# A change to a kernel

A Trainium2 kernel in raw Bass. Each change is traced through the code before it is run; then its result is given, and at the end why.

## The inputs

From the reference program:

~~~python
kernel_name = 'mk_vit_tower_cls_d1_tok_img768_r4_e47f2f'
~~~

The reference program's inputs, by name, type and shape:

~~~text
x: float32 [8, 3, 64, 64]
cls_tok: float32 [1, 1, 192]
L0_tok_W0: float32 [64, 48]
L0_tok_b0: float32 [64]
L0_tok_W1: float32 [64, 192]
L0_tok_b1: float32 [64]
L0_tok_W2: float32 [64, 768]
L0_tok_b2: float32 [64]
L0_tok_Wf: float32 [192, 192]
L0_tok_bf: float32 [192]
L0_tok_idx0: int32 [4096]
L0_tok_idx1: int32 [1024]
L0_tok_idx2: int32 [256]
L0_attn_A_real: float32 [192, 64]
L0_attn_A_imag: float32 [192, 64]
L0_attn_B_mat: float32 [192, 64]
L0_attn_C_mat: float32 [192, 64]
L0_attn_log_delta: float32 [192]
L0_ffn_w_fc: float32 [192, 6144]
L0_ffn_w_proj: float32 [6144, 192]
L0_ffn_w_gate: float32 [192, 8]
~~~

## The kernel

This version passes the check below. Parts that the changes do not touch are left out, as marked.

~~~python
import numpy as np
from contextlib import ExitStack
import concourse.bass as bass
from concourse import mybir
F32 = mybir.dt.float32
BF16 = mybir.dt.bfloat16
F16 = mybir.dt.float16
I32 = mybir.dt.int32
U32 = mybir.dt.uint32
ALU = mybir.AluOpType
ACT = mybir.ActivationFunctionType
AX = mybir.AxisListType
P = 128
B, CH, IMG = 8, 3, 64
D = 192
EMB = 64
GP = 16
# ... lines 18 to 20 left out
NS = 64
# ... lines 22 to 27 left out
assert ROW2 + 16 == P
# ... lines 29 to 31 left out
H, NE = 768, 8
HT = H // P
TILES = 2 * B + 1
ROWS = B * L
NBLK = (2 * ROWS + NE * (P - 1)) // P
XW = D + NE
WC = 1024
# ... lines 39 to 49 stand in the diff
TWO_PI = 6.2831845
LOWEST = -3.0e38
assert NBLK == 40 and NBLK % 8 == 0
HALF_ROWS = 1024
assert ROWS - HALF_ROWS < 2048
XS_RING, O_RING = 5, 6
_WIDTHS = [("ident", P), ("ltri", P), ("iota_s", P), ("iota_b", NBLK), ("off", 6), ("ids", 2 * TILES),
           ("valid", TILES), ("ew", NE), ("eidx", NE), ("sgn", B * TA), ("cmask", CG), ("regroup", P), ("row0", B), ("half0", B), ("ones", B), ("strips", B), ("row_no", 2), ("steps", TB), ("lead", 2)]
COL = {}
# ... lines 59 to 63 left out
def shape_constants():
# ... lines 65 to 68 left out
    put("ident", np.eye(P))
    put("ltri", p[:, None] < p[None, :])
    put("iota_s", p[None, :])
    put("iota_b", np.arange(NBLK)[None, :])
    low = (p < NS)[:, None]
    put("off", np.where(low, [[0.25, 0.25, 0.5, 0.25, 0.0, 0.25]], [[0.0, 0.5, 0.75, 0.25, 0.0, 0.0]]))
    rows = np.zeros((P, TILES), np.int64)
    valid = np.ones((P, TILES))
# ... lines 77 to 93 left out
    put("row0", (p == 0)[:, None] * np.ones((1, B)))
    put("half0", (p < NS)[:, None] * np.ones((1, B)))
    put("ones", np.ones((1, B)))
    put("steps", np.arange(TB)[None, :])
    put("lead", TWO_PI * np.where(low, [[0.25, 0.5]], [[0.5, 0.75]]))
# ... lines 99 to 109 left out
    for at, n in ((0, 64), (ROW2, 16)):
# ... lines 111 to 121 left out
    def inc(self, ins):
        ins.then_inc(self.s, 1)
        self.n += 1
# ... lines 125 to 129 left out
def bc(ap, axis, n):
    v = ap.unsqueeze(axis)
    shape = list(v.shape)
    shape[axis] = n
    return v.broadcast_to(shape)
def vit_layer(nc, t, out):
    with ExitStack() as ctx:
        def sb(name, shape, dt=F32):
            return ctx.enter_context(nc.sbuf_tensor(name, shape, dt))
        def sem(name):
            return ctx.enter_context(nc.semaphore(name))
        x_rows = nc.dram_tensor("x_rows", [ROWS, XW], F32, kind="Internal").ap()
        out_rows = out.rearrange("b l d -> (b l) d")
        cst = sb("cst", [P, NCONST])
        C = {n: cst[:, a:b] for n, (a, b) in COL.items()}
        ident = C["ident"]
# ... lines 146 to 177 left out
        ident16 = sb("ident16", [P, P], F16)
        ohb16 = sb("ohb16", [P, TILES + 1, NE], BF16)
        ltri16 = sb("ltri16", [P, P], BF16)
        ones16 = sb("ones16", [P, P], BF16)
# ... lines 182 to 184 left out
        blk_f = sb("blk_f", [P, 2 * TILES], F16)
        slt_f = sb("slt_f", [P, 2 * TILES], F16)
        blk_t = sb("blk_t", [P, 2 * TILES])
        blk_e = sb("blk_e", [P, NBLK])
        blk_ei = sb("blk_ei", [P, NBLK], I32)
        idx_f = sb("idx_f", [P, NBLK])
        idx = sb("idx", [P, NBLK], I32)
        blk_si = sb("blk_si", [P, NBLK], I32)
        blk_units = sb("blk_units", [P, NBLK], I32)
        late = sb("late", [P, NBLK])
        gsel = sb("gsel", [P, 2, NE])
        gate = sb("gate", [P, XS_RING])
        pick_consts = stats[:, :, :].rearrange("p k n -> p (k n)").bitcast(F16)
        ids16 = pick_consts[:, 0:2 * TILES]
        wsc_i = wsc[:, :].bitcast(I32)
        w_scale, fc_back, h_scale, out_back = wsc[:, 9:11], wsc[:, 11:12], wsc[:, 12:13], wsc[:, 13:14]
        def view(base, at, shape):
            n = int(np.prod(shape[1:]))
            v = base[0:shape[0], at:at + n]
            names = "abcd"[:len(shape) - 1]
            if len(names) > 1:
                v = v.rearrange(f"p ({' '.join(names)}) -> p {' '.join(names)}",
                                **{c: s for c, s in zip(names[1:], shape[2:])})
            return v, at + n
        u, _ = view(uroom, 0, [P, 2, B, D])
        h, _ = view(hroom, 0, [P, 2, B, D])
        byb1, at = view(hroom, B * D, [P, B, 8, 12])
        byb0, at = view(hroom, at, [P, 2, B, GP * CH])
        assert at <= 2 * B * D
        w2, _ = view(uroom, 0, [48, GP, EMB])
        wroom = sb("wroom", [P, 2 * N_FC + N_PJ])
        fc16 = wroom[:, 0:2 * N_FC].bitcast(F16)
        pj16 = wroom[:, 2 * N_FC:].bitcast(F16)
        ytab, at = view(wroom, 0, [P, 2, D, TB])
        ye, at = view(wroom, at, [P, D, TB])
        kd, at = view(wroom, at, [P, NG // 4, TA])
        kt_sb, at = view(wroom, at, [P, NG // 4, 2, 16])
        pick2, at = view(wroom, at, [P, 2, 2 * P])
        assert at <= N_FC
        fwd_k, at = view(wroom, N_FC, [P, 2, NFFT])
        t2, at = view(wroom, at, [48, 2, B, P])
        xe_ab, at = view(wroom, at, [P, 2, XP, D])
        assert at <= 2 * N_FC
        xtab, at = view(wroom, 2 * N_FC, [P, TA, D])
        xe_cd, at = view(wroom, at, [P, 2, XP, D])
        assert at <= 2 * N_FC + NE * HT * D
        xe = [xe_ab[:, 0], xe_ab[:, 1], xe_cd[:, 0], xe_cd[:, 1]]
        LAST_AT = 2 * P + 8
        SROOM = 15936
        sroom = sb("sroom", [P, SROOM])
        sm, at = view(sroom, 0, [P, 14, D])
        ssm, at = view(sroom, at, [P, 5, D])
        trig1, at = view(sroom, at, [P, 3, D])
        scr_f, at = view(sroom, at, [P, XP * D])
        px2, at = view(sroom, at, [P, 2, B * 48])
        raw1, at = view(sroom, at, [P, 8, B * 12])
        raw0, at = view(sroom, at, [P, 2, GP * B * 3])
        t1, at = view(sroom, at, [96, B, P])
        y1t, at = view(sroom, at, [EMB, B, 64])
        y2t, at = view(sroom, at, [EMB, B, P - ROW0])
        zt, at = view(sroom, at, [P, B, D])
        tok, at = view(sroom, at, [P, B, L])
        wf0, at = view(sroom, at, [EMB + 1, D])
        z_shared, at = view(sroom, at, [P, D])
        cls_row, at = view(sroom, at, [1, D])
        assert at <= SROOM, at
        yhat, at = view(sroom, 0, [P, KT, B, D])
# ... lines 252 to 260 stand in the diff
        x_last, at = view(sroom, at, [B, D])
        o_sb, _ = view(sroom, prod_at + 6144, [P, O_RING, D])
        unit_ab, at = view(sroom, at, [P, 2 * H])
        k0u, at = view(sroom, at, [B, 2, D])
        assert at <= SROOM, at
        xr_f, at = view(sroom, prod_at, [P, TILES * XW])
        xr = xr_f.rearrange("p (k w) -> p k w", w=XW)
        xr16 = xr_f.bitcast(F16).rearrange("p (k w) -> p k w", w=2 * XW)
        assert at <= prod_at + TILES * XW
        ohs_f, at = view(sroom, 0, [P, TILES * P])
        ohs = ohs_f.bitcast(F16).rearrange("p (n s k) -> p n s k", n=2, k=TILES)
        ohb_f, at = view(sroom, at, [P, TILES * NBLK])
        ohb = ohb_f.bitcast(F16).rearrange("p (n s k) -> p n s k", n=2, k=TILES)
        mvb_f, at = view(sroom, at, [P, TILES * NBLK])
        mvb = mvb_f.bitcast(F16).rearrange("p (n s k) -> p n s k", n=2, k=TILES)
        iota_f, _ = view(sroom, prod_at + 6144, [P, TILES * P // 2])
        iota16 = iota_f.bitcast(F16).rearrange("p (s k) -> p s k", k=TILES)
        picks_end = at
        gsel_e, at = view(sroom, picks_end, [P, NBLK, NE])
        ge_t, at = view(sroom, at, [P, NBLK, NE])
        xs_f, at = view(sroom, at, [P, XS_RING * XW])
        xs = xs_f.rearrange("p (k w) -> p k w", w=XW)
        xs16 = xs_f.bitcast(F16).rearrange("p (k w) -> p k w", w=2 * XW)
        assert at <= prod_at
        hs, at = view(sroom, 0, [P, 2, H])
        x3_f, at = view(sroom, at, [P, 3 * P])
        x3 = x3_f.bitcast(F16).rearrange("p (k w) -> p k w", k=2)
        hh_f, at = view(sroom, at, [P, H])
        hh = hh_f.bitcast(F16).rearrange("p (k w) -> p k w", k=2)
        hl_f, at = view(sroom, at, [P, H])
        hl = hl_f.bitcast(F16).rearrange("p (k w) -> p k w", k=2)
        assert at <= picks_end
# ... lines 293 to 295 left out
        def unit_buffer(n):
            room, kind = UNIT_ROOM[n // 3], n % 3
            if room == 0:
                return unit_ab[:, kind * H:(kind + 1) * H] if kind < 2 else stage_flat[:, 0:HT * D]
            base = uroom if room == 1 else hroom
            return base[:, kind * H:(kind + 1) * H] if kind < 2 else base[:, 2 * H:2 * H + HT * D]
        def unit_parts(n):
            e, kind = n // 3, n % 3
            if kind < 2:
                at = 2 * N_FC * kind + e * H
# ... lines 306 to 311 stand in the diff
            return 16 * (1 + (n % 3 == 1)) * sum(UNIT_ROOM[e] == UNIT_ROOM[n // 3] for e in range(n // 3 + 1))
        def x_tiles(c):
            if c == B // 2:
                return x_last[:, :], xr16[0:B, 2 * B, :]
            return (xp[:, c % 2].rearrange("p (l b) w -> p l b w", l=2),
# ... lines 317 to 320 left out
        ps = ctx.enter_context(nc.psum_tensor("ps", [P, 8, 512], F32))
        pf = ps[:, :, :].rearrange("p k n -> p (k n)")
        x3_ps = ps[:, 4, 0:3 * P // 2].bitcast(F16)
        pick2_ready, px2_in, id2_in = sem("pick2_ready"), sem("px2_in"), sem("id2_in")
        id1_in, id0_in = sem("id1_in"), sem("id0_in")
        ssm_in, const_in, tokw_in = sem("ssm_in"), sem("const_in"), sem("tokw_in")
        four_in, bound_taken = sem("four_in"), sem("bound_taken")
        trace_ready, squares_ps, squares_sb, nmr_ready = (sem("trace_ready"), sem("squares_ps"), sem("squares_sb"),
                                                          sem("nmr_ready"))
        expert_here = sem("expert_here")
# ... lines 331 to 337 stand in the diff
        byb1_ready, byb0_ready = sem("byb1_ready"), sem("byb0_ready")
        raw0_in = [sem("raw0a_in"), sem("raw0b_in")]
        vec_own = sem("vec_own")
        edge_zero = sem("edge_zero")
        abs_ready, e_ready, w_ready, ln_ready = sem("abs_ready"), sem("e_ready"), sem("w_ready"), sem("ln_ready")
# ... lines 343 to 360 left out
        y_ps, h2_ready, x_ready = sem("y_ps"), sem("h2_ready"), sem("x_ready")
# ... lines 362 to 364 left out
        strip_ps, strip_sb, lg_ready = sem("strip_ps"), sem("strip_sb"), sem("lg_ready")
# ... lines 366 to 371 left out
        base_out, x_out = sem("base_out"), sem("x_out")
        xs_clear, start_ready = sem("xs_clear"), sem("start_ready")
        landed, turn_taken = sem("landed"), sem("turn_taken")
        row_in = [sem(f"row_in{i}") for i in range(O_RING)]
        xs_in = [sem(f"xs_in{i}") for i in range(XS_RING)]
# ... lines 377 to 382 left out
        ROOTS = ["half"] + [("first", c) for c in range(B // 2)] + ["last"] + [("both", c) for c in range(B // 2)] + ["last"]
# ... lines 384 to 387 left out
        def root_tiles(a, n):
            if ROOTS[n] == "half":
# ... lines 390 to 392 left out
            part, c = ROOTS[n]
            if part == "first":
# ... lines 395 to 397 left out
        marks = {}
        @block.sync
        def _(sp):
            sp.dma_start(id1[:, :], t["id1"]).then_inc(id1_in, 16)
            sp.dma_start(id0[:, :], t["id0"]).then_inc(id0_in, 16)
            for n, name in enumerate(("a_real", "a_imag", "b_mat", "c_mat")):
                for half in range(2):
                    sp.dma_start(ssm[NS * half:NS * half + NS, n, :], t[name]).then_inc(rates_in if n < 2 else ssm_in, 16)
# ... lines 406 to 421 left out
            for rows in (slice(0, ROW0), slice(ROW2, P)):
# ... lines 423 to 435 left out
            def unit_loads_of(e, kinds=range(3)):
                at = e * H
                for n in [3 * e + kind for kind in kinds]:
                    before = [m for m in range(e) if UNIT_ROOM[m] == UNIT_ROOM[e]]
                    if before:
                        sp.wait_ge(piece_low, 3 * before[-1] + n % 3 + 1)
                    if n % 3 == 0:
                        sp.dma_start(unit_buffer(n), t["w_fc"][0:P, at:at + H]).then_inc(unit_in(n), 16)
                    elif n % 3 == 1:
                        for k in range(2):
                            sp.dma_start(unit_buffer(n)[D2 * k:D2 * k + D2], t["w_fc"][P:D, at:at + H]).then_inc(unit_in(n), 16)
                    else:
                        sp.dma_start(unit_buffer(n), t["w_proj"][:, e * HT * D:(e + 1) * HT * D]).then_inc(unit_in(n), 16)
            sp.wait_ge(bound_taken, 2 * BOUND_PIECES)
            sp.wait_ge(h_sb, 9)
            unit_loads_of(0)
            unit_loads_of(1)
            sp.wait_ge(uhat_ps, B)
            unit_loads_of(2)
            sp.wait_ge(h2_ready, B)
            sp.wait_ge(h2last_ready, 1)
# ... lines 457 to 473 stand in the diff
                sp.wait_ge(row_in[i % O_RING], 16 * (i // O_RING + 1))
                sp.sem_inc(landed, 1)
        @block.gpsimd
        def _(pool):
            nc.gpsimd.memset(y2t[:, :, :], 0.0).then_inc(edge_zero, 1)
# ... lines 479 to 486 left out
            for half in range(2):
                for g in range(GP):
                    nc.gpsimd.indirect_dma_start(
                        raw0[:, half, g * B * 3:(g + 1) * B * 3], None, t["px0"], bass.IndirectOffsetOnAxis(
                            ap=id0[:, half * GP + g:half * GP + g + 1].bitcast(U32), axis=0)).then_inc(raw0_in[half], 16)
# ... lines 492 to 509 left out
            def gather(i):
                r = i % XS_RING
                nc.gpsimd.indirect_dma_start(xs[:, r, :], None, x_rows, bass.IndirectOffsetOnAxis(
                    ap=idx[:, i:i + 1].bitcast(U32), axis=0), bounds_check=ROWS - 1,
                    oob_is_err=False).then_inc(xs_in[r], 16)
            def scatter(i):
                pool.wait_ge(landed, pool.value_load(blk_si[0:1, i:i + 1], min_val=1, max_val=NBLK + 1))
# ... lines 517 to 522 left out
            pool.wait_ge(xs_clear, 1)
            pool.wait_ge(x_out, 48)
            for i in range(XS_RING):
                gather(i)
            pool.wait_ge(start_ready, 1)
            for i in range(NBLK):
                scatter(i)
                if i + XS_RING < NBLK:
                    pool.wait_ge(gate_seen, 2 * i + 2)
                    gather(i + XS_RING)
            pool.wait_ge(landed, NBLK + 1)
        @block.scalar
        def _(act):
# ... lines 536 to 540 left out
            nc.scalar.activation(sm[:, 1], sm[:, 0], ACT.Exp, scale=-1.0).then_inc(e_ready, 1)
# ... lines 542 to 545 left out
            nc.scalar.activation(sm[:, 12], rate, ACT.Exp, scale=float(NT)).then_inc(env1_ready, 1)
            for b in range(TB):
                ins = nc.scalar.activation(ye[:, :, b], rate, ACT.Exp, scale=float(b))
            ins.then_inc(yenv_ready, 1)
            def xenvelopes():
                for a in range(TA):
                    ins = nc.scalar.activation(xtab[:, a], rate, ACT.Exp, scale=float(TB * a))
                    if a % XP == XP - 1:
                        ins.then_inc(xenv_ready, 1)
            def xsines(k):
                act.wait_ge(xfrac_ready, k + 1)
                nc.scalar.activation(xe[k], xe[k], ACT.Sin, scale=TWO_PI).then_inc(xsin_ready, 1)
            def xturns(k):
                for a in range(XP):
                    ins = nc.scalar.activation(xe[k][:, a], turn, ACT.Identity, scale=float(TB * (k * XP + a)),
                                               bias=C["off"][:, 0:1])
                ins.then_inc(xturn_ready, 1)
            def level1_patches():
                act.wait_ge(raw1_in, 16 * 8)
                nc.scalar.activation(byb1, raw1.rearrange("p g (b c) -> p b g c", b=B),
                                     ACT.Copy).then_inc(byb1_ready, 1)
            def level2():
# ... lines 568 to 573 left out
                nc.scalar.activation(t1.rearrange("p b s -> p (b s)"), pf[0:96, 2048:3072], ACT.Copy).then_inc(t1_sb, 1)
# ... lines 575 to 578 left out
            def level12_fused():
                act.wait_ge(z_ps, 1)
                nc.scalar.activation(zt[0:ROW0].rearrange("p (g b) d -> p g (b d)", b=2), ps[0:ROW0, 0:4, 0:2 * D],
                                     ACT.Copy).then_inc(z_sb, 1)
            def by_image(half):
                act.wait_ge(raw0_in[half], 16 * GP)
                nc.scalar.activation(byb0[:, half].rearrange("p b (g c) -> p b g c", g=GP),
                                     raw0[:, half].rearrange("p (g b c) -> p b g c", g=GP, b=B),
                                     ACT.Copy).then_inc(byb0_ready, 1)
            def turned(half, b0, b1):
                act.wait_ge(t0_ps, 1 + half + b0 // 2)
                at = 256 * b0 if half else 2048
                nc.scalar.activation(tok[ROW0:ROW2, b0:b1, 1 + P * half:1 + P * half + P],
                                     pf[ROW0:ROW2, at:at + (b1 - b0) * P].rearrange("p (b s) -> p b s", b=b1 - b0),
                                     ACT.Copy).then_inc(t0_sb, 1)
            def last_column():
                act.wait_ge(t0_sb, 1 + B // 2)
                nc.scalar.activation(last_col[ROW0:ROW2, :, :].rearrange("p b c -> p (b c)")[:, 0:B * B:B + 1],
                                     tok[ROW0:ROW2, :, NT], ACT.Copy).then_inc(last_ready, 1)
            def khat_inputs():
                act.wait_ge(kt_ps, 1)
                nc.scalar.activation(kt_sb.rearrange("p g b c -> p (g b c)"), ps[:, 6, 0:2 * D],
                                     ACT.Copy).then_inc(kt_ready, 1)
            def khat_copies():
                act.wait_ge(khat_ps, 1)
                nc.scalar.activation(khat[:, :, :].rearrange("p (x y) d -> p x (y d)", x=2), ps[:, 4:6, 0:2 * D], ACT.Copy)
                nc.scalar.activation(k0[:, :, :].rearrange("p k d -> p (k d)"), ps[0:B, 6, 0:2 * D],
                                     ACT.Copy).then_inc(khat_ready, 1)
            def fused(half):
                for c in range(4):
                    act.wait_ge(h_ps, 4 * half + c + 1)
                    ins = nc.scalar.activation(h[:, half, 2 * c:2 * c + 2, :].rearrange("p b d -> p (b d)"),
                                               ps[:, c, 0:2 * D], ACT.Copy)
                    ins.then_inc(h_sb if half else h_copied, 1)
                if half == 0:
                    act.wait_ge(h_copied, B // 2)
                    nc.scalar.activation(h[0:1, 0], bc(cls_row[:, :], 1, B), ACT.Copy).then_inc(h_sb, 4)
# ... lines 616 to 620 left out
            nc.scalar.activation(t2.rearrange("p q b s -> p (q b s)"), pf[0:48, 0:2048], ACT.Copy).then_inc(t2_sb, 1)
# ... lines 622 to 625 left out
            nc.scalar.activation(trig1[:, :], trig1[:, :], ACT.Sin, scale=TWO_PI).then_inc(sin1_ready, 1)
            for k in range(2):
                act.wait_ge(yfrac_ready, k + 1)
                nc.scalar.activation(ytab[:, k], ytab[:, k], ACT.Sin, scale=-TWO_PI, bias=C["lead"][:, k:k + 1]).then_inc(ysin_ready, 1)
# ... lines 630 to 646 left out
            def high_parts(*units):
                for n in units:
                    act.wait_ge(unit_in(n), unit_loads(n))
                    high, _, scale = unit_parts(n)
                    nc.scalar.activation(high, unit_buffer(n), ACT.Copy, scale=scale).then_inc(piece_high, 1)
            def first_norm(c):
                act.wait_ge(nmr_ready, c)
                for lt in range(2):
                    for b in (2 * c, 2 * c + 1):
                        j = 8 * lt + b
                        ins = nc.scalar.activation(u[:, lt, b], h[:, lt, b], ACT.Identity, scale=rstd[:, j:j + 1],
                                                   bias=nmr[:, j:j + 1])
                ins.then_inc(u_ready, 1)
            def second_norm(c):
# ... lines 661 to 663 left out
                for lt in range(2):
                    for m in range(2):
                        j = 8 * lt + 2 * c + m
                        nc.scalar.activation(xp[:, c % 2, 2 * lt + m, :], h[:, lt, 2 * c + m], ACT.Identity,
                                             scale=rstd[:, j:j + 1], bias=nmr[:, j:j + 1]).then_inc(x_ready, 1)
                x_high(c)
            def x_high(k):
                if k < B // 2:
                    act.wait_ge(x_ready, 4 * k + 4)
# ... lines 673 to 675 left out
                nc.scalar.activation(parts[..., 0:D], whole, ACT.Copy).then_inc(xhigh_ready, 1)
            def x_turned(c):
                act.wait_ge(xt_ps, c + 1)
                nc.scalar.activation(xt[:, 0, :], ps[:, x_bank(c), :], ACT.Copy)
                nc.scalar.activation(xt[0:D2, 1, :], ps[0:D2, x_bank(c) + 1, :], ACT.Copy).then_inc(xt_sb, 1)
            def strips(c):
                act.wait_ge(strip_ps, c + 1)
                nc.scalar.activation(lgt, ps[:, x_bank(c), 0:P], ACT.Copy).then_inc(strip_sb, 1)
            first_norm(1)
            act.wait_ge(u00_ps, 1)
            nc.scalar.activation(k0u[:, 1], ps[0:B, 5, 0:D], ACT.Copy).then_inc(u00_ready, 1)
            first_norm(2)
            act.wait_ge(h_ps, B + 1)
            nc.scalar.activation(h_last[:, :], ps[0:B, 7, LAST_AT:LAST_AT + D], ACT.Copy).then_inc(h_sb, 1)
            first_norm(3)
            act.wait_ge(scale_ready, 1)
            high_parts(0, 1, 2)
# ... lines 693 to 696 left out
            high_parts(3, 4, 5)
# ... lines 698 to 701 left out
            nc.scalar.activation(last_parts, ps[:, 2, 0:D], ACT.Copy).then_inc(parts_sb, 1)
            x_turned(2)
            second_norm(3)
            strips(2)
            x_turned(3)
            act.wait_ge(xt_ps, B // 2 + 1)
            nc.scalar.activation(xt_last[:, 0], ps[:, 2, 0:B], ACT.Copy)
# ... lines 709 to 720 stand in the diff
                                     ACT.Gelu_apprx_tanh, scale=fc_back).then_inc(hs_ready, 1)
                high_parts(*units_beside(i)[0:1])
                act.wait_ge(ht_ps, i + 1)
                nc.scalar.activation(hh[:, par].rearrange("p (k n) -> p k n", k=2), ps[:, 2:4, 0:H // 2], ACT.Copy, scale=h_scale).then_inc(hh_ready, 1)
                high_parts(*units_beside(i)[1:2])
            for i in range(NBLK):
                gelu(i, i % 2)
        @block.vector
        def _(dve):
            own = Chain(dve, vec_own)
# ... lines 731 to 762 left out
            def whole_turns(bank, n, m):
                return pf[:, 512 * bank:512 * bank + n * m].rearrange("p (a b) -> p a b", b=m)
            def turns(dst, steps, offset):
                return own.inc(v.tensor_scalar(dst, turn, float(steps), C["off"][:, offset:offset + 1], ALU.mult, ALU.add))
# ... lines 767 to 769 left out
            own.inc(v.tensor_scalar(pick2[:, 0], scr_f[:, 0:2 * P], C["row_no"][:, 0:1], None, ALU.is_equal))
            v.tensor_scalar(pick2[:, 1], scr_f[:, 0:2 * P], C["row_no"][:, 1:2], None, ALU.is_equal).then_inc(pick2_ready, 1)
# ... lines 772 to 777 left out
            own.link(v.tensor_tensor(y_turns, bc(turn, 2, TB), bc(C["steps"], 1, D), ALU.mult))
            for k in range(2):
                whole = whole_turns(4, D, TB)
                own.link(v.tensor_scalar(whole, y_turns, C["off"][:, 1 + k:2 + k], MAGIC, ALU.add, ALU.add))
# ... lines 782 to 784 left out
            def part(k):
# ... lines 786 to 794 left out
            for k in range(TA // XP):
                part(k)
# ... lines 797 to 811 left out
            for k in range(2):
                own.inc(v.tensor_tensor(ytab[:, k], ytab[:, k], bc(sm[:, 3 + k], 2, TB), ALU.mult))
# ... lines 814 to 820 left out
            def root(what):
                n = roots[0]
                assert ROOTS[n] == what
# ... lines 824 to 833 left out
            v.tensor_tensor(zt[ROW0:P].rearrange("p (g b) d -> p g b d", b=2),
                            ps[ROW0:P, 0:4, 0:2 * D].rearrange("p g (b d) -> p g b d", b=2),
                            bc(bc(z_shared[ROW0:P, :], 1, 2), 1, 4), ALU.add).then_inc(z_sb, 1)
# ... lines 837 to 854 left out
            def first_stats(c):
# ... lines 856 to 862 left out
                return root(("first", c))
# ... lines 864 to 869 left out
            def first_norm(c, n):
                dve.wait_ge(rstd_ready, n + 1)
                for half in range(2):
                    for b in (2 * c, 2 * c + 1):
                        ins = norm(8 * half + b, P, h[:, half, b], u[:, half, b])
# ... lines 875 to 885 left out
            def low_parts(*units):
                for n in units:
                    dve.wait_ge(piece_high, n + 1)
                    high, low, scale = unit_parts(n)
                    v.scalar_tensor_tensor(out=low, in0=unit_buffer(n), scalar=scale, in1=high, op0=ALU.mult,
                                           op1=ALU.subtract).then_inc(piece_low, 1)
            def traces():
                dve.wait_ge(bound_taken, 2 * BOUND_PIECES)
                diag = rt[:, :, :, :].rearrange("p a k e -> p (a k e)")[:, 0:2 * P].rearrange("p (w n) -> p w n", w=2)
                own.link(v.tensor_tensor(diag, ps[:, 7, 0:2 * P].rearrange("p (w n) -> p w n", w=2), bc(ident, 1, 2), ALU.mult))
                v.tensor_reduce(squares[:, :], diag, AX.X, ALU.add).then_inc(trace_ready, 1)
                own.inc(v.tensor_copy(ident16[:, :], ident))
                own.inc(v.tensor_copy(ltri16[:, :], C["ltri"]))
                own.inc(v.memset(ones16[:, :], 1.0))
                own.inc(v.memset(ohb16[:, TILES], 0.0))
            def scales():
# ... lines 902 to 914 left out
                v.tensor_scalar(wsc_i[:, 9:14], wsc_i[:, 2:7], 23, None, ALU.arith_shift_left).then_inc(scale_ready, 1)
            def products(c, f):
# ... lines 917 to 919 left out
                kr, ki = (bc(khat[:, 2 * k + f], 1, 2) for k in range(2))
# ... lines 921 to 944 left out
            def pair_logits(c):
                dve.wait_ge(logit_ps, c + 1)
                v.tensor_copy(lg[:, 0:2 * B].rearrange("p (l b) e -> p l b e", l=2)[:, :, 2 * c:2 * c + 2, :],
                              ps[:, x_bank(c) + 1, 0:P].rearrange("p (l b e) -> p l b e", l=2, b=2)[..., 0:NE]).then_inc(lg_ready, 1)
# ... lines 949 to 962 left out
            mean_times_root(1, n1, nmr_ready)
            traces()
            dve.wait_ge(khat_ready, 1)
            products(0, 0)
            mean_times_root(2, n2, nmr_ready)
# ... lines 968 to 973 stand in the diff
            first_norm_last()
            low_parts(0, 1, 2)
            n0 = second_stats(0)
            products(2, 0)
            mean_times_root(0, n0, norm_ready)
# ... lines 979 to 983 left out
            n2 = second_stats(2)
            pair_logits(0)
            mean_times_root(2, n2, norm_ready)
            n3 = second_stats(3)
            pair_logits(1)
# ... lines 989 to 997 stand in the diff
            own.inc(v.tensor_copy(lg[0:B, 2 * B], ps[0:B, 2, P:P + NE]))
            pair_logits(3)
            dve.wait_ge(lg_ready, B // 2)
            own.sync()
            ew = bc(C["ew"], 1, TILES)
            def pick(src, top, oh):
                own.link(v.tensor_reduce(top, src, AX.X, ALU.max))
                own.link(v.tensor_tensor(rt[:, 0], src, bc(top, 2, NE), ALU.is_equal))
                own.link(v.tensor_tensor(rt[:, 0], rt[:, 0], ew, ALU.mult))
                own.link(v.tensor_reduce(rs[:, 3], rt[:, 0], AX.X, ALU.max))
                own.link(v.tensor_tensor(oh, ew, bc(rs[:, 3], 2, NE), ALU.is_equal))
# ... lines 1009 to 1014 left out
            v.tensor_tensor(ohb16[:, 0:TILES], rt[:, 0], bc(C["valid"], 2, NE), ALU.mult).then_inc(oh_ready, 1)
# ... lines 1016 to 1020 left out
            own.inc(v.tensor_tensor(rt[:, 1], oh1[:, :, :], bc(rs[:, 7], 2, NE), ALU.mult))
            own.link(v.tensor_tensor(rt[:, 2], oh2[:, :, :], bc(rs[:, 8], 2, NE), ALU.mult))
            v.tensor_tensor(xr[:, :, D:XW], rt[:, 1], rt[:, 2], ALU.add).then_inc(gates_ready, 1)
# ... lines 1024 to 1031 left out
            own.link(v.scalar_tensor_tensor(out=rt[:, 0], in0=bc(cnt[:, 3], 1, TILES), scalar=float(P), in1=rank[:, 0:TILES],
# ... lines 1033 to 1043 left out
            marks["blocks"] = own.n
            dve.wait_ge(iota_ready, 1)
            blk_k, slt_k, ids_k = (a.rearrange("p (n k) -> p n k", n=2) for a in (blk_f[:, :], slt_f[:, :], ids16))
            own.link(v.tensor_tensor(ohb, bc(iota16[:, 0:NBLK], 1, 2), bc(blk_k, 2, NBLK), ALU.is_equal))
            own.inc(v.tensor_tensor(mvb, ohb, bc(ids_k, 2, NBLK), ALU.mult))
            for n in range(2):
                v.tensor_tensor(ohs[:, n], iota16, bc(slt_k[:, n], 1, P), ALU.is_equal).then_inc(pick_ready, 1)
            own.link(v.tensor_tensor(ge_t, bc(C["iota_b"], 2, NE), bc(cnt[:, 2], 1, NBLK), ALU.is_ge))
# ... lines 1052 to 1057 left out
            signed = ps[:, 0, 0:NBLK]
# ... lines 1059 to 1063 left out
            own.inc(v.tensor_tensor(gsel_e, bc(C["eidx"], 1, NBLK), bc(blk_e[:, :], 2, NE), ALU.is_equal))
            own.link(v.tensor_tensor(ge_t, ge_t, bc(cnt[:, 2], 1, NBLK), ALU.mult))
# ... lines 1066 to 1070 left out
            def gates(i):
                r = i % XS_RING
                v.tensor_tensor(gsel[:, i % 2], xs[:, r, D:XW], gsel_e[:, i, :], ALU.mult).then_inc(gate_seen, 1)
                dve.wait_ge(gate_seen, 2 * i + 1)
                v.tensor_reduce(gate[:, r:r + 1], gsel[:, i % 2], AX.X, ALU.add).then_inc(gate_seen, 1)
            def output(i):
# ... lines 1077 to 1079 left out
                    dve.wait_ge(landed, i - O_RING + 2)
                v.tensor_scalar(o_sb[:, i % O_RING], ps[:, 5 + i % 2, 0:D], gate[:, i % XS_RING:i % XS_RING + 1], None,
                                ALU.mult).then_inc(o_ready, 1)
            def hidden(i):
                par = i % 2
                dve.wait_ge(hh_ready, i + 1)
# ... lines 1086 to 1098 stand in the diff
                    turned(i + 1, (i + 1) % 2)
                    gates(i + 1)
                low_parts(*units_beside(i - 1)[1:2])
                output(i - 1)
                low_parts(*units_beside(i)[0:1])
                hidden(i)
            output(NBLK - 1)
        @block.tensor
        def _(pe):
            mm = nc.tensor.matmul
            def beside(n):
                for _ in range(n):
                    mm(ps[:, 1, 0:P], lhsT=ones16[:, :], rhs=ltri16[:, :], start=True, stop=True)
            pe.wait_ge(const_in, 16)
            pe.wait_ge(px2_in, 16)
            pe.wait_ge(pick2_ready, 1)
            for q in range(2):
                for b in range(B):
                    at = (q * B + b) * P
                    for k in range(2):
                        ins = mm(pf[0:48, at:at + P], lhsT=px2[:, k, b * 48:(b + 1) * 48], rhs=pick2[:, k].rearrange("p (s q) -> p q s", q=2)[:, q],
                                 start=k == 0, stop=k == 1)
            ins.then_inc(t2_ps, 1)
            def bounds(n):
# ... lines 1123 to 1125 left out
                for k in range(WC // P):
                    part = room[:, k * P:(k + 1) * P]
                    ins = mm(ps[:, 7, w * P:(w + 1) * P], lhsT=part, rhs=part, start=n % BOUND_PIECES == 0 and k == 0,
# ... lines 1129 to 1134 left out
            for g in range(GP):
                q, gg = g // 8, g % 8
                ins = mm(ps[0:EMB, 3, 0:B * 16], lhsT=w2[:, g, :],
# ... lines 1138 to 1141 left out
            for b in range(B):
                k = 2048 + b * P
                ins = nc.tensor.transpose(pf[0:96, k:k + P], byb1[:, b].rearrange("p g c -> p (g c)"), ident)
# ... lines 1145 to 1148 left out
            for k in range(2):
                ins = mm(ps[0:EMB, 6, :], lhsT=w1[:, k, :], rhs=t1[:, :, k * 64:(k + 1) * 64], start=k == 0, stop=k == 1)
# ... lines 1151 to 1153 left out
            def turn_level0(half):
                pe.wait_ge(byb0_ready, half + 1)
                for b in range(B):
                    k = 512 * (b // 2) + P * (b % 2) if half else 2048 + P * b
                    ins = mm(pf[ROW0:ROW2, k:k + P], lhsT=byb0[:, half, b], rhs=ident, start=True, stop=True)
                    if half and b % 2:
                        ins.then_inc(t0_ps, 1)
                if not half:
                    ins.then_inc(t0_ps, 1)
            def fused(half):
                for c in range(4):
                    if half:
                        pe.wait_ge(t0_sb, 2 + c)
                    for m in range(2):
                        at = P * half
                        ins = mm(ps[:, c, m * D:(m + 1) * D], lhsT=tok[:, 2 * c + m, at:at + P],
# ... lines 1170 to 1174 left out
            mm(ps[ROW0:P, 6, 0:D], lhsT=w0[:, :], rhs=wf0[:, :], start=True, stop=True).then_inc(zs_ps, 1)
            for b in range(B):
                mm(ps[0:ROW0, b // 2, (b % 2) * D:(b % 2) * D + D], lhsT=y1t[:, b, :], rhs=wf[:, 0, :],
                   start=True, stop=True)
                ins = mm(ps[ROW0:P, b // 2, (b % 2) * D:(b % 2) * D + D], lhsT=y2t[:, b, :], rhs=wf[:, 1, :],
# ... lines 1180 to 1193 left out
            for g in range(NG):
                rows, at = TA * (g % 4), 2048 + (g // 4) * P
                ins = mm(pf[rows:rows + TA, at:at + P],
# ... lines 1197 to 1204 left out
            for g in range(NG // 4):
                for b in range(4):
                    ins = mm(ps[TA * b:TA * b + TA, 6, TA * g:TA * g + TA], lhsT=kd[:, g, :],
                             rhs=C["regroup"][:, TA * b:TA * b + TA], start=True, stop=True)
# ... lines 1209 to 1212 left out
            for kt in range(KT):
                dst = ps[:, 4 + kt // 2, (kt % 2) * D:(kt % 2) * D + D]
                for b in range(2):
                    mm(dst, lhsT=fwd_k[:, b, kt * P:(kt + 1) * P], rhs=kt_sb[:, :, b], start=b == 0, stop=b == 1)
            mm(ps[0:B, 6, 0:D], lhsT=C["half0"], rhs=ytab[:, 0, :, 0], start=True, stop=True)
            mm(ps[0:B, 6, D:2 * D], lhsT=C["ones"], rhs=sm[:, 13], start=True, stop=True).then_inc(khat_ps, 1)
            def transform(c):
                pe.wait_ge(u_ready, c + 1)
                for f in range(2):
# ... lines 1222 to 1225 left out
                    for k in range(2):
                        kt = 2 * k + f
                        for m in range(2):
                            ins = mm(ps[:, 2 * f + k, 0:2 * D], lhsT=fwd[:, m, kt * P:(kt + 1) * P],
# ... lines 1230 to 1234 left out
            mm(ps[:, 7, 2 * P:2 * P + 2], lhsT=C["ones"][:, 0:1].broadcast_to([P, P]), rhs=squares[:, :], start=True,
               stop=True).then_inc(squares_ps, 1)
            pe.wait_ge(khat_ready, 1)
            mm(ps[0:B, 5, 0:D], lhsT=C["row0"], rhs=u[:, 0, 0, :], start=True, stop=True).then_inc(u00_ps, 1)
            def turn_x(c):
                pe.wait_ge(x_ready, 4 * c + 4)
                if c == 1:
                    pe.wait_ge(h2_ready, 6)
                elif c:
                    pe.wait_ge(lg_ready, c - 1)
                for m in range(4):
                    nc.tensor.transpose(ps[:, x_bank(c), m * P:(m + 1) * P], xp[:, c % 2, m, 0:P], ident)
                    ins = nc.tensor.transpose(ps[0:D2, x_bank(c) + 1, m * P:(m + 1) * P], xp[:, c % 2, m, P:D], ident)
                ins.then_inc(xt_ps, 1)
            def logit_strips(c):
                pe.wait_ge(xt_sb, c + 1)
                for k, (w, rows) in enumerate(((wga, P), (wgb, D2))):
                    for m in range(4):
                        ins = mm(ps[TA * m:TA * m + TA, x_bank(c), 0:P], lhsT=w[:, :], rhs=xt[0:rows, k, m * P:(m + 1) * P],
                                 start=k == 0, stop=k == 1)
                ins.then_inc(strip_ps, 1)
            def logits_back(c):
                pe.wait_ge(strip_sb, c + 1)
                nc.tensor.transpose(ps[:, x_bank(c) + 1, 0:P], lgt, ident).then_inc(logit_ps, 1)
            def inverse(c, *halves):
# ... lines 1260 to 1262 left out
                for lt in halves:
                    for kt in range(KT):
                        ins = mm(ps[:, y_bank(c) + lt, 0:2 * D], lhsT=inv[:, kt, lt * P:(lt + 1) * P],
                                 rhs=yhat[:, kt, 2 * c:2 * c + 2, :], start=kt == 0, stop=kt == KT - 1)
                    ins.then_inc(y_ps, 1)
            def last_positions():
                sgn = C["sgn"].rearrange("p (b c) -> p b c", b=B)
                for c in range(B // 2):
                    for m in range(2):
                        for f in range(2):
                            at = TA * (2 * m + f)
                            ins = mm(ps[at:at + TA, 2, 0:D], lhsT=sgn[:, 2 * c + m, :], rhs=yhat[:, 2 + f, 2 * c + m, :],
# ... lines 1275 to 1279 left out
            for b in range(B):
                ins = mm(ps[0:B, 7, LAST_AT:LAST_AT + D], lhsT=last_col[:, b, :], rhs=zt[:, b, :], start=b == 0, stop=b == B - 1)
# ... lines 1282 to 1299 left out
            mm(ps[0:B, 3, 0:D], lhsT=C["strips"], rhs=last_parts, start=True, stop=True).then_inc(ylast_ps, 1)
            logit_strips(2)
            pe.wait_ge(h2_ready, B)
            beside(18)
            turn_x(3)
            pe.wait_ge(xlast_ready, 1)
            nc.tensor.transpose(ps[:, 2, 0:B], x_last[:, 0:P], ident[0:B, 0:B])
            nc.tensor.transpose(ps[0:D2, 3, 0:B], x_last[:, P:D], ident[0:B, 0:B]).then_inc(xt_ps, 1)
            logits_back(2)
            beside(10)
            logit_strips(3)
            pe.wait_ge(xt_sb, B // 2 + 1)
# ... lines 1312 to 1317 stand in the diff
            for j in range(TILES):
                n = TILES - j
# ... lines 1320 to 1334 stand in the diff
                for k in range(3):
                    ins = nc.tensor.transpose(x3_ps[:, k * P:(k + 1) * P], xs16[:, r, k * P:(k + 1) * P], ident16[:, :])
                ins.then_inc(bt_ps, 1)
# ... lines 1338 to 1348 stand in the diff
                    pe.wait_ge(o_ready, i - 1)
                for k in range(HT):
                    mm(ps[:, 5 + par, 0:D], lhsT=hh[:, par, k * P:(k + 1) * P],
                       rhs=pj16[:, bass.ds(e * HT * D + (N_PJ + k * D), D)], start=k == 0, stop=False)
                pe.wait_ge(hl_ready, i + 1)
                for k in range(HT):
                    for hidden in (hh, hl):
                        ins = mm(ps[:, 5 + par, 0:D], lhsT=hidden[:, par, k * P:(k + 1) * P],
# ... lines 1357 to 1359 left out
            def turn_hidden(i, par):
                pe.wait_ge(hs_ready, i + 1)
                for k in range(HT):
                    ins = nc.tensor.transpose(ps[:, 2 + k // 3, (k % 3) * P:(k % 3 + 1) * P],
                                              hs[:, par, k * P:(k + 1) * P], ident)
                ins.then_inc(ht_ps, 1)
            def expert(i):
                return pe.value_load(blk_ei[0:1, i:i + 1], min_val=0, max_val=NE - 1)
            pe.wait_ge(expert_ready, 1)
            pe.wait_ge(idx_ready, 1)
            def units_of_expert(i):
                if i < NE:
                    pe.wait_ge(piece_low, pe.value_load(blk_units[0:1, i:i + 1], min_val=3, max_val=UNITS))
                    pe.sem_inc(expert_here, 1)
                elif i == NE:
                    pe.wait_ge(piece_low, UNITS)
# ... lines 1376 to 1393 stand in the diff
    from concourse.bass_utils import run_bass_kernel_spmd
    a = {k: np.asarray(v) for k, v in inputs.items()}
    x = a["x"]
    def patches(p):
        n = IMG // p
# ... lines 1399 to 1427 left out
~~~

## The check

Each version is built for the chip and then run in the instruction-level simulator with its race detector on. The run must end, and the outputs must be finite and agree with the reference within bounds. A version can fail by a data race, a semaphore race, a deadlock, NaN or inf, wrong values, a read of memory that it has not written, or a refusal by the build. The simulator fills memory that was never written with NaN and refuses most reads of bytes that still belong to an earlier tile.

## Change 1, to the kernel above

~~~diff
--- before.py
+++ after.py
@@ -39,11 +39,12 @@
 N_FC, N_PJ = NE * H, NE * HT * D
 BOUND_PIECES = D * N_FC // P // WC
 UNITS = 3 * NE
-UNIT_ROOM = [0, 0, 1, 0, 2, 1, 0, 2]
-READY_UNITS = 11
+UNIT_ROOM = [0, 0, 1, 2, 0, 1, 2, 0]
+ARRAY_LOWS = range(3, 9)
+READY_UNITS = 15
+BESIDE = [(15, 16), (17,), (18, 19), (20,), (21, 22), (23,)]
 def units_beside(i):
-    first = READY_UNITS + 2 * i
-    return [n for n in (first, first + 1) if n < UNITS]
+    return BESIDE[i] if i < len(BESIDE) else ()
 assert D * N_FC // P == N_PJ == BOUND_PIECES * WC
 EPS = 1e-5
 MAGIC = 1.5 * 2.0 ** 23
@@ -252,9 +253,12 @@
         prod_at = at
         at += TILES * XW
         xt, at = view(sroom, at, [P, 2, 4 * P])
+        scaled_ident, _ = view(sroom, prod_at + 6144 - 5 * P // 2, [P, 2, P])
+        minus16_f, _ = view(sroom, prod_at + 6144 - P // 2, [P, P // 2])
+        minus16 = minus16_f.bitcast(F16)
         xt_last, at = view(sroom, at, [P, 2, B])
         lgt, at = view(sroom, at, [P, P])
-        assert at <= prod_at + 6144
+        assert at <= prod_at + 6144 - 5 * P // 2
         cross, _ = view(wroom, D * TB, [P, 2, 2, 2, D])
         at = prod_at + 6144
         xp, at = view(sroom, at, [P, 2, 4, D])
@@ -306,6 +310,9 @@
                 return fc16[:, at:at + H], fc16[:, at + N_FC:at + N_FC + H], w_scale[:, 0:1]
             at = e * HT * D
             return pj16[:, at:at + HT * D], pj16[:, at + N_PJ:at + N_PJ + HT * D], w_scale[:, 1:2]
+        def low_banks(n):
+            at = 1 + 3 * (n % 2)
+            return ps[:, at:at + (2 if n % 3 < 2 else 3), 0:2 * D]
         def unit_in(n):
             return units_in[3 * UNIT_ROOM[n // 3] + n % 3]
         def unit_loads(n):
@@ -331,7 +338,7 @@
         rates_in, logd_in, fk_in = sem("rates_in"), sem("logd_in"), sem("fk_in")
         bound_in = [sem(f"bound_in{i}") for i in range(4)]
         units_in = [sem(f"units_in{i}") for i in range(9)]
-        scale_ready = sem("scale_ready")
+        scale_ready, turns_ready, low_ps = sem("scale_ready"), sem("turns_ready"), sem("low_ps")
         piece_high, piece_low = sem("piece_high"), sem("piece_low")
         xhigh_ready, xlow_ready = sem("xhigh_ready"), sem("xlow_ready")
         raw1_in = sem("raw1_in")
@@ -457,17 +464,19 @@
             for lt in range(2):
                 sp.dma_start(out[:, P * lt:P * lt + P, :].rearrange("b l d -> l b d"), h[:, lt]).then_inc(base_out, 16)
             sp.dma_start(out[:, NT, :], h_last[:, :]).then_inc(base_out, 16)
-            unit_loads_of(3, (0, 1))
+            sp.wait_ge(base_out, 48)
+            sp.wait_ge(x_ready, 2 * B)
+            unit_loads_of(3)
             rows = x_rows.rearrange("(b l) w -> l b w", b=B)
             sp.wait_ge(gates_ready, 1)
             sp.wait_ge(xlow_ready, B // 2 + 1)
             for lt in range(2):
                 sp.dma_start(rows[P * lt:P * lt + P], xr[:, B * lt:B * lt + B, :]).then_inc(x_out, 16)
             sp.dma_start(rows[NT], xr[0:B, 2 * B, :]).then_inc(x_out, 16)
-            unit_loads_of(3, (2,))
-            sp.wait_ge(base_out, 48)
             sp.sem_inc(landed, 1)
-            for e in range(4, NE):
+            unit_loads_of(4)
+            sp.wait_ge(xs_in[1], 16)
+            for e in range(5, NE):
                 unit_loads_of(e)
             sp.wait_ge(x_out, 48)
             for i in range(NBLK):
@@ -709,12 +718,28 @@
             nc.scalar.activation(xt_last[0:D2, 1], ps[0:D2, 3, 0:B], ACT.Copy).then_inc(xt_sb, 1)
             x_high(B // 2)
             strips(3)
+            def array_low(*units):
+                for n in units:
+                    act.wait_ge(low_ps, n - ARRAY_LOWS[0] + 1)
+                    _, low, _ = unit_parts(n)
+                    banks = low_banks(n)
+                    nc.scalar.activation(low.rearrange("p (k n) -> p k n", n=2 * D), banks, ACT.Copy).then_inc(piece_low, 1)
             act.wait_ge(xlow_ready, B // 2)
             nc.scalar.activation(iota16, bc(C["iota_s"], 2, TILES), ACT.Copy).then_inc(iota_ready, 1)
-            high_parts(*range(6, 9))
+            act.wait_ge(piece_low, ARRAY_LOWS[0])
+            array_low(3)
+            high_parts(6)
+            array_low(4)
             act.wait_ge(gap_ready, 1)
             nc.scalar.activation(rs[:, 5], rs[:, 4], ACT.Exp).then_inc(gexp_ready, 1)
-            high_parts(9, 10)
+            high_parts(7, 8)
+            array_low(5)
+            nc.scalar.activation(xs, bc(bc(C["ones"][:, 0], 1, XS_RING), 2, XW), ACT.Copy, scale=0.0).then_inc(xs_clear, 1)
+            high_parts(9, 10, 11)
+            array_low(6, 7)
+            high_parts(12, 13)
+            array_low(8)
+            high_parts(14)
             def gelu(i, par):
                 act.wait_ge(fc_ps, i + 1)
                 nc.scalar.activation(hs[:, par].rearrange("p (k n) -> p k n", k=2), ps[:, 0:2, 0:H // 2],
@@ -968,6 +993,10 @@
             n3 = first_stats(3)
             products(0, 1)
             scales()
+            dve.wait_ge(scale_ready, 1)
+            for w in range(2):
+                own.inc(v.tensor_scalar(scaled_ident[:, w], ident, w_scale[:, w:w + 1], None, ALU.mult))
+            v.tensor_scalar(minus16, ident, -1.0, None, ALU.mult).then_inc(turns_ready, 1)
             mean_times_root(3, n3, nmr_ready)
             products(1, 0)
             products(1, 1)
@@ -989,9 +1018,7 @@
             mean_times_root(3, n3, norm_ready)
             last_positions()
             pair_logits(2)
-            low_parts(3, 4)
             own.inc(v.memset(lg[:, 2 * B], 0.0))
-            v.memset(xs, 0.0).then_inc(xs_clear, 1)
             own.inc(v.tensor_copy(ids16, C["ids"]))
             own.sync()
             dve.wait_ge(last_logit_ps, 1)
@@ -1086,13 +1113,15 @@
                 v.scalar_tensor_tensor(out=hl[:, par].rearrange("p (k n) -> p k n", k=2), in0=ps[:, 2:4, 0:H // 2],
                                        scalar=h_scale, in1=hh[:, par].rearrange("p (k n) -> p k n", k=2),
                                        op0=ALU.mult, op1=ALU.subtract).then_inc(hl_ready, 1)
-            low_parts(5, 6, 7)
             turned(0, 0)
             gates(0)
-            low_parts(8, 9, 10)
+            dve.wait_ge(piece_low, ARRAY_LOWS[-1] + 1)
+            low_parts(9, 10)
             turned(1, 1)
             gates(1)
+            low_parts(11, 12)
             hidden(0)
+            low_parts(13, 14)
             low_parts(*units_beside(0)[0:1])
             for i in range(1, NBLK):
                 if i + 1 < NBLK:
@@ -1312,6 +1341,22 @@
             mm(ps[0:B, 2, P:P + NE], lhsT=xt_last[:, 0], rhs=wga[:, 0:NE], start=True, stop=False)
             mm(ps[0:B, 2, P:P + NE], lhsT=xt_last[0:D2, 1], rhs=wgb[:, 0:NE], start=False, stop=True).then_inc(last_logit_ps, 1)
             logits_back(3)
+            def array_low(*units):
+                for n in units:
+                    pe.wait_ge(piece_high, n + 1)
+                    if n < ARRAY_LOWS[0] + 2:
+                        pe.wait_ge(lg_ready, B // 2)
+                    else:
+                        pe.wait_ge(piece_low, n - 1)
+                    high, _, _ = unit_parts(n)
+                    banks = low_banks(n)
+                    for k in range(2 if n % 3 < 2 else 3):
+                        part = slice(2 * D * k, 2 * D * k + 2 * D)
+                        mm(banks[:, k], lhsT=scaled_ident[:, n % 3 // 2], rhs=unit_buffer(n)[:, part], start=True, stop=False)
+                        ins = mm(banks[:, k], lhsT=minus16, rhs=high[:, part], start=False, stop=True)
+                    ins.then_inc(low_ps, 1)
+            pe.wait_ge(turns_ready, 1)
+            array_low(3, 4)
             pe.wait_ge(oh_ready, 1)
             mm(ps[:, 7, 0:(TILES + 1) * NE], lhsT=ltri16[:, :], rhs=ohb16[:, :, :].rearrange("p k e -> p (k e)"),
                start=True, stop=False)
@@ -1320,15 +1365,15 @@
                 ins = mm(ps[:, 7, (j + 1) * NE:(TILES + 1) * NE], lhsT=ones16[:, :], rhs=bc(ohb16[:, j], 1, n),
                          start=False, stop=j == TILES - 1)
             ins.then_inc(rank_ps, 1)
-            pe.wait_ge(vec_own, marks["blocks"])
-            beside(20)
+            array_low(5, 6)
             for k in range(2 * TILES):
                 if k % TILES == 0:
                     pe.wait_ge(pick_ready, k // TILES + 1)
                 ins = mm(ps[:, 0, 0:NBLK], lhsT=ohs[:, k // TILES, :, k % TILES], rhs=mvb[:, k // TILES, :, k % TILES],
                          start=k == 0, stop=k == 2 * TILES - 1)
             ins.then_inc(slot_ps, 1)
-            beside(50)
+            array_low(7, 8)
+            beside(20)
             def turn_rows(i):
                 r = i % XS_RING
                 pe.wait_ge(xs_in[r], 16 * (i // XS_RING + 1))
@@ -1338,11 +1383,15 @@
             def up(i, e, par):
                 pe.wait_ge(bt_sb, i + 1)
                 for half in range(2):
+                    if half and i + 1 < NBLK:
+                        units_of_expert(i + 1)
+                        e_next = expert(i + 1)
                     for n, (x, w) in enumerate(((0, 0), (2, 0), (0, 1), (1, 2), (1, 3))):
                         ins = mm(ps[:, half, 0:H // 2], lhsT=x3[:, par, x * P:(x + 1) * P],
                                  rhs=fc16[:, bass.ds(e * H + (w * N_FC + half * (H // 2)), H // 2)],
                                  start=n == 0, stop=n == 4)
                 ins.then_inc(fc_ps, 1)
+                return e_next if i + 1 < NBLK else None
             def down(i, e, par, first):
                 pe.wait_ge(hh_ready, i + 1)
                 if not first:
@@ -1376,18 +1425,16 @@
             units_of_expert(0)
             e_before = expert(0)
             turn_rows(0)
-            up(0, e_before, 0)
+            e = up(0, e_before, 0)
             turn_rows(1)
             turn_hidden(0, 0)
             for i in range(1, NBLK):
-                units_of_expert(i)
-                e = expert(i)
-                up(i, e, i % 2)
+                e_next = up(i, e, i % 2)
                 if i + 1 < NBLK:
                     turn_rows(i + 1)
                 down(i - 1, e_before, (i - 1) % 2, i <= 2)
                 turn_hidden(i, i % 2)
-                e_before = e
+                e_before, e = e, e_next
             down(NBLK - 1, e_before, 1, False)
 def kernel(**inputs):
     import concourse.bacc as bacc
~~~

### Trace

1. Hunks in order.
- `UNIT_ROOM`, `ARRAY_LOWS` (units 3..8), `READY_UNITS` and `BESIDE` change: which buffer each expert uses and when.
- `scaled_ident` and `minus16` are added in `sroom` just under `prod_at + 6144`.
- `low_banks(n)` names PSUM banks for a unit's low part; semaphores `turns_ready` and `low_ps` are added.
- SP reorders `unit_loads_of(3)`, `(4)` and the rest, with waits on `base_out`, `x_ready` and `xs_in[1]`.
- ScalarE gains `array_low`, takes over the clearing of `xs`, and reorders `high_parts`.
- VectorE writes the two scaled identities, drops `low_parts(3..8)` and the `xs` memset, and waits for `piece_low` 9.
- TensorE gains `array_low(3, 4)`, `(5, 6)`, `(7, 8)`, drops the `vec_own` wait, and changes `beside` counts.
- `up` prefetches the next expert.

2. Room table. `[0, 0, 1, 2, 0, 1, 2, 0]`: expert 1 follows 0, 4 follows 1, 5 follows 2, 6 follows 3, 7 follows 4. The loader waits `piece_low >= 3 * before[-1] + n % 3 + 1`: for unit 12 that is 4, for unit 14 it is 6, for unit 21 it is 13. A low part made by the array counts only after TensorE has read the buffer, since ScalarE waits `low_ps` first. `BESIDE` lists 15..23 once each, so all 24 units are covered.

3. Is `piece_low` now counted by two engines out of order? VectorE makes 0..2; ScalarE waits `piece_low, ARRAY_LOWS[0]` = 3 before unit 3; VectorE waits `ARRAY_LOWS[-1] + 1` = 9 before unit 9. The count rises in unit order and each value has one meaning.

4. Space of the new identities. `2 * P` = 256 floats start at `prod_at + 5824`, and `minus16` takes 64 floats at 6080, ending at 6144. Below them: 17 * 200 = 3400, `xt` 1024, `xt_last` 16, `lgt` 128, together 4568, under 5824. The older tenants of those bytes are early scratch. Reckoning the widths with `TA` 32 and `XP` 8 puts `tok` there, read by the fused matmuls before `h` is copied out; VectorE's `first_stats` works on that `h`. The exact wait of `first_stats` is left out. Nothing contradicts the order.

5. New operands. The up units give H = 768 = 2 * 384 columns, the down units HT * D = 1152 = 3 * 384; 384 fp32 fit one 2 KiB bank. Each bank's group opens with `start=True` on the fp32 product and closes with the fp16 one. The groups lie in separate banks, so neither clears the other's bits.

6. `xs` cleared by ScalarE: the input is `C["ones"][:, 0]` broadcast to [P, 5, 200], scaled by 0.0, giving finite zeros. The floats are 4176..5176 of `sroom`, inside the old `yhat`. TensorE read `yhat` before `logit_strips(3)`, whose `strip_ps` ScalarE's `strips(3)` awaits. Pool still waits `xs_clear`.

7. Deadlock? SP waits `xs_in[1]` 16 before expert 5. Gather 1 needs `xs_clear`, which follows `array_low(5)`; that needs only units of experts 0 to 2 (loaded) and routing. `x_out` is issued before that wait. ScalarE's `high_parts(9, 10, 11)` come after `xs_clear`, and expert 3 is loaded before `gates_ready`. No cycle shows.

8. Banks of the first TensorE trips. `at = 1 + 3 * (n % 2)`:
- n = 3: banks 4, 5. n = 4: banks 1, 2.
- n = 5: banks 4, 5, 6. n = 6: banks 1, 2.
- n = 7: banks 4, 5. n = 8: `8 % 3` is 2, so three banks 1, 2, 3.

For 3 and 4 the wait is `lg_ready, B // 2` = 4. VectorE's copy of the last logits from bank 2 is ahead of `pair_logits(3)` in the same queue, and `logits_back(3)` had waited `strip_sb`. For n >= 5 the wait is `piece_low, n - 1`: unit n - 2 has been copied out, which is the previous user of the same bank set. Between array units the reuse is ordered. Rank uses bank 7 and slots bank 0, so neither meets them.

9. What comes after unit 8? The TensorE text is `array_low(7, 8)` and then `beside(20)`. `beside` is `mm(ps[:, 1, 0:P], lhsT=ones16..., rhs=ltri16..., start=True, stop=True)`: bank 1, columns 0..127, with no wait inside. Unit 8's result is in bank 1, columns 0..383, until ScalarE's `array_low(8)` copies `banks` = banks 1..3. ScalarE does that after `low_ps` 6, and behind `high_parts(9, 10, 11)`, `array_low(6, 7)` and `high_parts(12, 13)`.

Could an earlier wait hold `beside` back? Before unit 8, TensorE waited `piece_low >= 7`, meaning units 0..6 only. Nothing between `ins.then_inc(low_ps, 1)` and the twenty matmuls waits for `piece_low` 9. So the twenty writes and the ScalarE read touch the same bank and bytes, unordered. The Trainium skill's PSUM page says a TensorE write and a ScalarE read of one bank and quadrant at once is a collision, and that a semaphore must guard it by bank. Should the writes land first, the low part of unit 8 becomes prefix counts in 128 columns.

10. The old `beside(50)` stood at this place with bank 1 free of pending data; the new layout puts a result there.

11. Remaining places. `turn_rows(0)` writes bank 4 after `xs_in[0]`, and `units_of_expert(0)` may ask for as little as `min_val=3`. ScalarE's copy of unit 7 from banks 4, 5 is then not guaranteed either, since only `piece_low` 7 was awaited and unit 7 counts as 8. `up(0)` writes bank 1 after `bt_sb` 1, and VectorE's `turned(0, 0)` precedes its wait for 9. These depend on `blk_units`, whose making is left out. The prefetch in `up` asks `units_of_expert(i + 1)` in order, and `expert_here` still counts once per i below 8.

12. Weighing: the certain fault is `beside(20)` over unit 8's bank 1, unordered on every schedule; the bank 4 case is second and only possible. Wrong values would follow from the first, but a race detector meets the unordered pair itself. The forecast is a data race between TensorE and ScalarE on PSUM bank 1.

Verdict before the run: it fails with a data race (chance of passing: 4 in 100).

### Result

The version failed with a data race.

~~~text
PsumBankConflict: PSUM bank conflict (core 0): Activation READ(ps) and the earlier PE WRITE(ps) both use PSUM bank 1, partitions 0-31, and nothing orders them: the earlier instruction is PE instruction #648 and engine Activation is only synchronized with PE instructions through #628.
Prior Instruction I-3377 :  PE Matmult out=[dt.float32@ps_set+512:[[4096, 128], [1, 128]]] in=[dt.bfloat16@ltri16_set:[[128, 128], [1, 128]], dt.bfloat16@ones16_set:[[128, 128], [1, 128]]] start_tensor_calc=True stop_tensor_calc=True tile_size=(128, 128) tile_position=(0, 0) 
Current Instruction I-1456 : ACT Activation wait:S[low_ps]>=6 out=[dt.float16@wroom_set+36096:[[43008, 128], [1, 1152]]] in=[dt.float32@ps_set+512:[[4096, 128], [512, 3], [1, 384]], 0, 1, 0] func=ActivationFunctionType.Copy  update:S[piece_low]++1
~~~

## Trying a fix

Step 9 found it: PE #648 is the last matmul of `beside(20)`, `low_ps` 6 covers only through #628, and I-1456 is `array_low(8)`. One `piece_low` 9 wait before `beside(20)` also closes step 11's bank 4 case with `turn_rows(0)`.

~~~diff
--- before.py
+++ after.py
@@ -1374,4 +1374,5 @@
             ins.then_inc(slot_ps, 1)
             array_low(7, 8)
+            pe.wait_ge(piece_low, ARRAY_LOWS[-1] + 1)
             beside(20)
             def turn_rows(i):
~~~

Count 9 means ScalarE has copied units 7 and 8, so banks 1 to 5 are free for `beside` and `turn_rows(0)`. VectorE counts 10 only after its own wait for 9. The new wait closes no cycle: ScalarE reaches `array_low(8)` through units 9 to 13, whose loads need at most `piece_low` 5 and routing already done. The remaining risk is a later fault in the prefetch or unit schedule. Chance of passing: 84 in 100.

The patched version passed the check.

The run confirms that the ordered program passes the check; the patched version was not run on a chip. The patch cures the fault. It gives up the overlap of `beside(20)` with ScalarE's copies of units 7 and 8, and `turn_rows(0)` now also waits for unit 8, though its bank 4 needs only unit 7 copied. Whether the bank 4 pair would have raced without the wait was not tested alone.

## Why change 1 failed

The deciding rule comes from the Trainium skill's PSUM page: accesses by two engines to one PSUM bank and quadrant must be ordered by a semaphore.

In the passing kernel `beside(50)` wrote the same bank, but no low part was waiting there to be copied.

On a chip the result could be wrong (not run): the filler can overwrite 128 columns of the result before they are copied, and the skill page says that two such accesses at the same time raise `PSUM_COLLISION` and mostly give the reader wrong data.

The trace in hindsight. Step 9 decided it, and it holds: the latest `piece_low` wait before the filler, 7, covers only units 0..6. The banks, the buffer-reuse waits 4, 6 and 13, the offsets 5824 and 4568 past `prod_at`, and 4176..5176 of `sroom` also hold.

Step 4 rested on reckoned widths and left-out lines for the earlier tenants. Step 11's doubt over bank 4 rested on the unseen `blk_units`, and the message does not settle it.

To carry over. When a change parks results in PSUM banks for another engine to copy out, check that every later access to those banks and quadrants by an engine other than the copying one, filler matmuls included, is ordered after the copy's completion.
